# A change to a kernel

A Trainium2 kernel in raw Bass. Each change is traced through the code before it is run; then its result is given, and at the end why.

## The inputs

From the reference program:

~~~python
kernel_name = 'mk_conv_seq_d1_conv_nchw16_5d5294'
~~~

The reference program's inputs, by name, type and shape:

~~~text
x: float32 [16, 16, 197, 768]
L0_conv_down_w: float32 [192, 768]
L0_conv_down_b: float32 [192]
L0_conv_ldw_w: float32 [192, 1, 3, 3]
L0_conv_lpw_w: float32 [192, 192]
L0_conv_lnorm_g: float32 [192]
L0_conv_lnorm_b: float32 [192]
L0_conv_tdw_w: float32 [192, 1, 3]
L0_conv_tpw_w: float32 [192, 192]
L0_conv_tmlp_w1: float32 [384, 192]
L0_conv_tmlp_b1: float32 [384]
L0_conv_tmlp_w2: float32 [192, 384]
L0_conv_tmlp_b2: float32 [192]
L0_conv_tnorm_g: float32 [192]
L0_conv_tnorm_b: float32 [192]
L0_conv_attn_in_w: float32 [576, 192]
L0_conv_attn_in_b: float32 [576]
L0_conv_attn_out_w: float32 [192, 192]
L0_conv_attn_out_b: float32 [192]
L0_conv_aproj_w: float32 [192, 192]
L0_conv_aproj_b: float32 [192]
L0_conv_anorm_g: float32 [192]
L0_conv_anorm_b: float32 [192]
L0_conv_gate_w1: float32 [192, 384]
L0_conv_gate_b1: float32 [192]
L0_conv_gate_w2: float32 [576, 192]
L0_conv_gate_b2: float32 [576]
L0_conv_up_w: float32 [768, 192]
L0_conv_up_b: float32 [768]
L0_conv_cls_w: float32 [768, 192]
L0_conv_cls_b: float32 [768]
~~~

## The kernel

This version passes the check below. Parts that the changes do not touch are left out, as marked.

~~~python
from contextlib import ExitStack
import concourse.bass as bass
from concourse import mybir
F32 = mybir.dt.float32
U32 = mybir.dt.uint32
ACT = mybir.ActivationFunctionType
ALU = mybir.AluOpType
AX = mybir.AxisListType
B, T, SIDE, C, A = 16, 16, 14, 768, 192
HW = SIDE * SIDE
PT = 2 * HW
HA = A // 2
KC = C // 128
PAIRS = T // 2
NPAIR = B * PAIRS
HID = 2 * A
KH = HID // 128
TOPK, HEADS = 8, 4
DH = A // HEADS
NANC = T * TOPK
EPS = 1e-5
PITCH = SIDE + 1
FP = PITCH * PITCH
GUARD = PITCH + 1
ROWS = 2 * SIDE + 1
SPAN = ROWS * PITCH
# ... lines 27 to 40 left out
NSETUP = 2 * A + 2 * HID
CHAIN = {
# ... lines 43 to 49 left out
def after(engine, clip, step):
    steps = CHAIN[engine]
    return clip * len(steps) + (steps.index(step) + 1)
def build(nc, xp, xcls, wdown, w96, wsetup, wcls, w2, aout, v96, v48, v128, consts, out, outcls):
    ds = bass.ds
    with ExitStack() as ctx:
        def sb(name, shape, dt=F32):
            return ctx.enter_context(nc.sbuf_tensor(name, shape, dt))
        def sem(name):
            return ctx.enter_context(nc.semaphore(name))
        WD = sb("WD", [128, KC, A])
        W = sb("W", [HA, NW96])
        W1P = sb("W1P", [HA, 2, HID])
        W2 = sb("W2", [128, KH, A])
        AOUT = sb("AOUT", [DH, HEADS, A])
        VA = sb("VA", [HA, NV96])
        VH = sb("VH", [DH, 3, HEADS])
        VP = sb("VP", [128, KH + 2 * KC])
        CST = sb("CST", [128, 2, 128])
        ONES = sb("ONES", [HA, 128])
        EPSC = sb("EPSC", [HA, 1])
        WARM = sb("WARM", [HA, 1])
        WM = sb("WM", [128, 8])
# ... lines 73 to 78 left out
        LPW, UP, AIN = wt("lpw", A), wt("up", C), wt("attn_in", 3 * A)
        APR, GW1, GW2 = wt("aproj", A), wt("gate1", A), wt("gate2", 3 * A)
        LDW = vec("ldw").rearrange("p (h k) -> p h k", k=9)
        TDW = vec("tdw").rearrange("p (h k) -> p h k", k=3)
        IDENT, MASK = CST[:, 0, :], CST[:, 1, :]
        XA = sb("XA", [128, KC, PT])
        XC = sb("XC", [128, KC, PT])
        PH = sb("PH", [HA, 2, GUARD + 4 * FP + 2])
        DL = sb("DL", [HA, 2, T + 2, HW])
        NRM = sb("NRM", [HA, 4, PAIRS, PT])
        CV = sb("CV", [HA, 2, 2 * FP])
        TV = sb("TV", [HA, 2, PT])
        GL = sb("GL", [HA, 2, PT])
        H1 = sb("H1", [128, KH, PT])
        AD = sb("AD", [HA, 2, PT])
        PD = sb("PD", [HA, 2, 2, PT])
        ADS = sb("ADS", [HA, PT])
        SQ = sb("SQ", [HA, 2, PT])
        SQS = sb("SQS", [HA, 2, PT])
        RY = sb("RY", [HA, 2, PT])
        RT = sb("RT", [HA, 2, PT])
        FT = sb("FT", [HA, 2, PT])
        FU = sb("FU", [HA, 2, 2, PT])
        FS = sb("FS", [HA, 2, B * T])
        MX = sb("MX", [1, 2, TOPK])
        IDN = sb("IDN", [1, 2 * TOPK], U32)
        IDX = sb("IDX", [1, 2 * PAIRS, 2 * TOPK], U32)
        DPS = sb("DPS", [HA, 2, 2, PAIRS])
        G = sb("G", [HA, 2, 2, NANC])
        TOK = sb("TOK", [HA, 2, NANC])
        QH = sb("QH", [DH, HEADS, NANC])
        KHD = sb("KHD", [DH, HEADS, NANC])
        VV = sb("VV", [NANC, A])
        S = sb("S", [NANC, HEADS, NANC])
        ST = sb("ST", [NANC, HEADS, NANC])
        SM = sb("SM", [NANC, 3, HEADS])
        OH = sb("OH", [DH, HEADS, NANC])
        A1 = sb("A1", [HA, 2, NANC])
        A2 = sb("A2", [HA, 2, NANC])
        XCN = sb("XCN", [HA, 2, NANC])
        ASQ = sb("ASQ", [HA, 2, NANC])
        AY = sb("AY", [HA, NANC])
        AT = sb("AT", [HA, NANC])
        Z = sb("Z", [HA, 2, NANC])
        GIN = sb("GIN", [HA, 4])
        GH = sb("GH", [HA, 2])
        GT = sb("GT", [HA, 6])
        GM = sb("GM", [HA, 2])
        GG = sb("GG", [HA, 6])
        GB = sb("GB", [HA, 6])
        GC = sb("GC", [HA, 2])
        PS = ctx.enter_context(nc.psum_tensor("PS", [128, 8, 512], F32))
# ... lines 131 to 141 left out
        delta_ready = sem("delta_ready")
# ... lines 143 to 153 left out
        local_out = sem("local_out")
# ... lines 155 to 158 left out
        w2_done = sem("w2_done")
        trans_out = sem("trans_out")
# ... lines 161 to 170 left out
        scattered = sem("scattered")
# ... lines 172 to 176 left out
        chain_dve = sem("chain_dve")
# ... lines 178 to 183 left out
        WEIGHT_LOADS = 10
# ... lines 185 to 187 left out
        HK = KC // 2
        def halves(bank, n=PT, p=HA):
# ... lines 190 to 202 left out
        def _(sp):
# ... lines 204 to 221 left out
            AHEAD = PAIRS + 2
# ... lines 223 to 244 left out
        def _(pe):
            setup = XC[0:HA].rearrange("p k n -> p (k n)")
            TPW = setup[:, 0:2 * A].rearrange("p (h c) -> p h c", h=2)
# ... lines 248 to 264 left out
            def down_start(s):
                pe.wait_ge(h_ready, KH * s)
            def down_blocks(s, blocks):
                for k in blocks:
                    if k % HK == 0:
                        pe.wait_ge(xa_loaded[k // HK], 16 * s + 16)
                    for m in range(2):
                        mm = nc.tensor.matmul(PS[0:HA, m, 0:PT], WD[:, k, HA * m:HA * m + HA], XA[:, k, :],
                                              start=(k == 0), stop=(k == KC - 1))
                    if k % HK == HK - 1:
                        mm.then_inc(xa_used, 1)
            def down(s):
                down_start(s)
                down_blocks(s, range(KC))
            def local(s):
                pe.wait_ge(conv_gelu, 2 * s + 2)
                pe.wait_ge(trans_out, 2 * s + 1)
                for m in range(2):
                    for h in range(2):
                        mm = nc.tensor.matmul(PS[0:HA, 2 + m, 0:PT], LPW[:, h, HA * m:HA * m + HA], GL[:, h, :],
                                              start=(h == 0), stop=(h == 1))
                mm.then_inc(lpw_done, 1)
            def salience(s):
                pe.wait_ge(abs_summed, s + 1)
                pe.wait_ge(newton_a, s)
                nc.tensor.matmul(PS[0:1, 7, 0:PT], ONES[:, 0:1], ADS[:], start=True, stop=True).then_inc(sal_ready, 1)
            def hidden(s, blocks=range(KH), with_a=True):
                if blocks[0] == 0:
                    pe.wait_ge(tconv_gelu, s + 1)
                    if with_a:
                        pe.wait_ge(ph_ready, 2 * s + 4)
                    pe.wait_ge(newton_a, s + 1)
                for m in blocks:
                    for h in range(2):
                        mm = nc.tensor.matmul(PS[:, (0, 1, 6)[m], 0:PT], W1P[:, h, 128 * m:128 * m + 128], TV[:, h, :],
                                              start=(h == 0), stop=(h == 1))
                    mm.then_inc(w1_done, 1)
            def transition(s):
                pe.wait_ge(local_out, s + 1)
                for k in range(KH):
                    pe.wait_ge(h_ready, KH * s + (KH + k + 1))
                    for m in range(2):
                        mm = nc.tensor.matmul(PS[0:HA, 2 + m, 0:PT], W2[:, k, HA * m:HA * m + HA], H1[:, k, :],
                                              start=(k == 0), stop=(k == KH - 1))
                mm.then_inc(w2_done, 1)
            def stats(s, with_a=True):
                for n in range(2):
                    pe.wait_ge(sq_summed, 2 * s + (n + 2))
                    if n and with_a:
                        pe.wait_ge(topk_step, 5 * s + 10)
                    mm = nc.tensor.matmul(PS[0:HA, 6 + n, 0:PT], ONES[:, 0:HA], SQS[:, n, :], start=True, stop=True)
                mm.then_inc(stats_done, 1)
            def up_block(k, m):
                pe.wait_ge(resid, KC * k + (m + 1))
                for h in range(2):
                    mm = nc.tensor.matmul(PS[:, 4 + m % 2, 0:PT], UP[:, h, 128 * m:128 * m + 128],
                                          FU[:, k & 1, h, :], start=(h == 0), stop=(h == 1))
                mm.then_inc(up_done, 1)
            def up(k):
                pe.wait_ge(scattered, k + 2)
                for m in range(KC):
                    up_block(k, m)
            def up_after_chain(k, c):
                pe.wait_ge(scattered, k + 2)
                for m, step in ((0, "gate2"), (1, "newton1")):
                    pe.wait_ge(chain_dve, after("dve", c, step))
                    up_block(k, m)
                for m in range(2, KC):
                    up_block(k, m)
            def heads(c):
                if not isinstance(c, int) or c:
                    pe.wait_ge(resid, KC * PAIRS * c - (KC - 2))
                pe.wait_ge(chain_dve, after("dve", c, "tok"))
                for part in range(2):
                    for hd in range(HEADS):
                        col = part * A + hd * DH
                        for h in range(2):
                            mm = nc.tensor.matmul(PS[0:DH, 4 + part, hd * NANC:(hd + 1) * NANC], AIN[:, h, col:col + DH],
                                                  TOK[:, h, :], start=(h == 0), stop=(h == 1))
                mm.then_inc(chain_pe, 1)
            def values(c):
                pe.wait_ge(chain_dve, after("dve", c, "q"))
                for h in range(2):
                    mm = nc.tensor.matmul(PS[:, 4, 0:A], TOK[:, h, :], AIN[:, h, 2 * A:3 * A], start=(h == 0), stop=(h == 1))
                mm.then_inc(chain_pe, 1)
            def scores(c):
                pe.wait_ge(chain_dve, after("dve", c, "k"))
                for hd in range(HEADS):
                    mm = nc.tensor.matmul(PS[:, 5, hd * NANC:(hd + 1) * NANC], QH[:, hd, :], KHD[:, hd, :], start=True, stop=True)
                mm.then_inc(chain_pe, 1)
            def turn(c):
                pe.wait_ge(chain_act, after("act", c, "v"))
                pe.wait_ge(chain_dve, after("dve", c, "prob"))
                for hd in range(HEADS):
                    mm = nc.tensor.transpose(PS[:, 4, hd * NANC:(hd + 1) * NANC], S[:, hd, :], IDENT)
                mm.then_inc(chain_pe, 1)
            def mix(c):
                pe.wait_ge(chain_dve, after("dve", c, "turned"))
                for hd in range(HEADS):
                    mm = nc.tensor.matmul(PS[0:DH, 5, hd * NANC:(hd + 1) * NANC], VV[:, hd * DH:(hd + 1) * DH], ST[:, hd, :],
                                          start=True, stop=True)
                mm.then_inc(chain_pe, 1)
            def attn_out(c):
                pe.wait_ge(chain_dve, after("dve", c, "mixed"))
                for m in range(2):
                    for hd in range(HEADS):
                        mm = nc.tensor.matmul(PS[0:HA, 4, m * NANC:(m + 1) * NANC], AOUT[:, hd, HA * m:HA * m + HA],
                                              OH[:, hd, :], start=(hd == 0), stop=(hd == HEADS - 1))
                mm.then_inc(chain_pe, 1)
            def anchors(c):
                pe.wait_ge(chain_dve, after("dve", c, "out"))
                for m in range(2):
                    for h in range(2):
                        mm = nc.tensor.matmul(PS[0:HA, 5, m * NANC:(m + 1) * NANC], APR[:, h, HA * m:HA * m + HA],
                                              A1[:, h, :], start=(h == 0), stop=(h == 1))
                mm.then_inc(chain_pe, 1)
            def mean_gate1(c):
                pe.wait_ge(chain_dve, after("dve", c, "ap_scaled"))
                for h in range(2):
                    nc.tensor.matmul(PS[0:HA, 4, 0:NANC], ONES[:, 0:HA], A2[:, h, :], start=(h == 0), stop=(h == 1))
                for m in range(2):
                    for q in range(4):
                        mm = nc.tensor.matmul(PS[0:HA, 4, 256 + m:257 + m], GW1[:, q, HA * m:HA * m + HA],
                                              GIN[:, q:q + 1], start=(q == 0), stop=(q == 3))
                mm.then_inc(chain_pe, 1)
            def anchor_var(c):
                pe.wait_ge(chain_act, after("act", c, "square"))
                for h in range(2):
                    mm = nc.tensor.matmul(PS[0:HA, 5, 0:NANC], ONES[:, 0:HA], ASQ[:, h, :], start=(h == 0), stop=(h == 1))
                mm.then_inc(chain_pe, 1)
            def gate2(c):
                pe.wait_ge(chain_act, after("act", c, "gelu"))
                for q in range(6):
                    for h in range(2):
                        mm = nc.tensor.matmul(PS[0:HA, 4, 300 + q:301 + q], GW2[:, h, HA * q:HA * q + HA], GH[:, h:h + 1],
                                              start=(h == 0), stop=(h == 1))
                mm.then_inc(chain_pe, 1)
            def upper_half(s):
                local(s - 1)
                hidden(s - 1, (0,))
                salience(s)
                hidden(s - 1, (1, 2))
                transition(s - 1)
            def first_pair(b):
                s, c = b * PAIRS, b - 1
                down_start(s)
                down_blocks(s, (0, 1, 2))
                heads(c)
                down_blocks(s, (3,))
                values(c)
                scores(c)
                down_blocks(s, (4, 5))
                turn(c)
                stats(s - 2)
                mix(c)
                local(s - 1)
                attn_out(c)
                hidden(s - 1, (0,))
                anchors(c)
                salience(s)
                hidden(s - 1, (1, 2))
                mean_gate1(c)
                transition(s - 1)
                anchor_var(c)
                gate2(c)
            def other_pairs(b):
                with pe.Fori(1, PAIRS) as j:
                    s = b * PAIRS + j
                    k = s - (PAIRS + 1)
                    down_start(s)
                    down_blocks(s, (0, 1))
                    pe.wait_ge(scattered, k + 2)
                    for m in range(4):
                        up_block(k, m)
                        if m == 1:
                            stats(s - 2)
                        if m < 3:
                            down_blocks(s, (m + 2,))
                    down_blocks(s, (5,))
                    up_block(k, 4)
                    up_block(k, 5)
                    upper_half(s)
            down(0)
            salience(0)
# ... lines 449 to 451 left out
                down(j)
                stats(j - 2)
                upper_half(j)
            first_pair(1)
            with pe.Fori(2, B) as b:
                other_pairs(b - 1)
                first_pair(b)
                up_after_chain((b - 1) * PAIRS - 1, b - 1)
            other_pairs(B - 1)
            s, c = NPAIR, B - 1
            heads(c)
            values(c)
            scores(c)
            stats(s - 2, False)
            turn(c)
            local(s - 1)
            mix(c)
            hidden(s - 1, (0, 1, 2), False)
            attn_out(c)
            transition(s - 1)
            anchors(c)
            mean_gate1(c)
            stats(s - 1, False)
            anchor_var(c)
            gate2(c)
            up_after_chain(s - PAIRS - 1, c)
            with pe.Fori(NPAIR - PAIRS, NPAIR) as k:
                up(k)
            pe.wait_ge(cls_loaded, 32)
            pe.wait_ge(cls_mean, 1)
            WC = XC[0:HA].rearrange("p k n -> p (k n)")[:, 0:2 * C].rearrange("p (h n) -> p h n", h=2)
            for m in range(KC):
                pe.wait_ge(resid, KC * NPAIR + 2)
                if m >= 2:
                    pe.wait_ge(cls_out, m - 1)
# ... lines 487 to 491 left out
        def _(act):
# ... lines 493 to 498 left out
            def take_ph(s, j):
                act.wait_ge(xa_used, 2 * s + 4)
                hold(act, delta_ready, 2 * s)
                for h in range(2):
                    nc.scalar.activation(window(PH, h, ph_base(j & 1)),
                                         PS[0:HA, h, 0:PT].rearrange("p (f r c) -> p f r c", f=2, c=SIDE),
                                         ACT.Identity, bias=vec("down_b")[:, h:h + 1]).then_inc(ph_ready, 1)
            def take_abs(s, b, j):
                act.wait_ge(delta_ready, 2 * s + 2)
                hold(act, abs_summed, s)
                for h in range(2):
                    nc.scalar.activation(AD[:, h, :], DL[:, h, ds(2 * j + 1, 2), :].rearrange("p f n -> p (f n)"), ACT.Abs,
                                         accum_out=DPS[:, h, b & 1, ds(j, 1)]).then_inc(abs_ready, 1)
            def take_local(s, j):
                act.wait_ge(lpw_done, s + 1)
                hold(act, fused, s + 1)
                nc.scalar.activation(NRM[:, 0:2, j, :], halves(2), ACT.Identity).then_inc(local_out, 1)
                act.wait_ge(local_out, s + 1)
                hold(act, sq_summed, 2 * s + 1)
                nc.scalar.activation(SQ[:], NRM[:, 0:2, j, :], ACT.Square).then_inc(sq_ready, 1)
            def tconv_gelu_of(s):
                act.wait_ge(tconv_taps, 6 * s + 6)
                nc.scalar.activation(TV[:], TV[:], ACT.Gelu).then_inc(tconv_gelu, 1)
            def hidden_gelus(s):
                act.wait_ge(w2_done, s + 1)
                for m in range(KH):
                    act.wait_ge(w1_done, KH * s + (m + 2))
                    nc.scalar.activation(H1[:, m, :], PS[:, (0, 1, 6)[m], 0:PT], ACT.Gelu,
                                         bias=VP[:, m:m + 1]).then_inc(h_ready, 1)
            def take_transition(s, j):
                hold(act, w2_done, s + 2)
                for h in range(2):
                    nc.scalar.activation(NRM[:, 2 + h, j, :], PS[0:HA, 2 + h, 0:PT], ACT.Identity,
                                         bias=vec("mlp_b2")[:, h:h + 1]).then_inc(trans_out, 1)
                act.wait_ge(trans_out, 2 * s + 3)
                hold(act, sq_summed, 2 * s + 2)
                nc.scalar.activation(SQ[:], NRM[:, 2:4, j, :], ACT.Square).then_inc(sq_ready, 1)
            def conv_gelus(s):
                act.wait_ge(conv_taps, 18 * s + 18)
                act.wait_ge(lpw_done, s)
                for h in range(2):
                    nc.scalar.activation(GL[:, h, :].rearrange("p (f r c) -> p f r c", f=2, c=SIDE),
                                         window(CV, h, 0), ACT.Gelu).then_inc(conv_gelu, 1)
            def gelu_table():
                nc.scalar.activation(WARM[:], EPSC[:], ACT.Gelu)
            def rsqrts(s):
                act.wait_ge(stats_done, s + 2)
                act.wait_ge(normed, s + 1)
                act.wait_ge(normed_trans, s + 1)
                nc.scalar.activation(RY[:], halves(6), ACT.Abs_reciprocal_sqrt, bias=EPSC[:]).then_inc(rs_first, 1)
                act.wait_ge(rs_first, s + 1)
                nc.scalar.activation(RT[:], RY[:], ACT.Square).then_inc(rs_square, 1)
# ... lines 551 to 555 left out
            def take_values(c):
                act.wait_ge(chain_pe, after("pe", c, "v"))
                nc.scalar.activation(VV[:], PS[:, 4, 0:A], ACT.Identity).then_inc(chain_act, 1)
            def attn_exp(c):
                act.wait_ge(chain_dve, after("dve", c, "shifted"))
                nc.scalar.activation(S[:], S[:], ACT.Exp).then_inc(chain_act, 1)
            def anchor_squares(c):
                act.wait_ge(chain_dve, after("dve", c, "centred"))
                nc.scalar.activation(ASQ[:], XCN[:], ACT.Square).then_inc(chain_act, 1)
            def gate_gelu(c):
                act.wait_ge(chain_dve, after("dve", c, "gate1"))
                nc.scalar.activation(GH[:], GH[:], ACT.Gelu).then_inc(chain_act, 1)
            def gate_exp(c):
                act.wait_ge(chain_dve, after("dve", c, "gshift"))
                nc.scalar.activation(GT[:], GT[:], ACT.Exp).then_inc(chain_act, 1)
            def anchor_rsqrt(c):
                act.wait_ge(chain_pe, after("pe", c, "var"))
                nc.scalar.activation(AY[:], PS[0:HA, 5, 0:NANC], ACT.Abs_reciprocal_sqrt, bias=EPSC[:]).then_inc(chain_act, 1)
                act.wait_ge(chain_act, after("act", c, "rsqrt"))
                nc.scalar.activation(AT[:], AY[:], ACT.Square).then_inc(chain_act, 1)
            def first_pair(b):
                s, c = b * PAIRS, b - 1
                take_values(c)
                attn_exp(c)
                take_ph(s, 0)
                rsqrts(s - 2)
                conv_gelus(s - 1)
                take_abs(s, b, 0)
                tconv_gelu_of(s - 1)
                take_local(s - 1, PAIRS - 1)
                hidden_gelus(s - 1)
                anchor_squares(c)
                gate_gelu(c)
                take_transition(s - 1, PAIRS - 1)
                gate_exp(c)
                anchor_rsqrt(c)
                act.wait_ge(chain_dve, after("dve", c, "const2"))
                weigh(s - PAIRS, 0)
            def pair(s, b, j):
                take_ph(s, j)
                conv_gelus(s - 1)
                take_abs(s, b, j)
                tconv_gelu_of(s - 1)
                take_local(s - 1, j - 1)
                hidden_gelus(s - 1)
                take_transition(s - 1, j - 1)
            def other_pairs(b):
                with act.Fori(1, PAIRS) as j:
                    s = b * PAIRS + j
                    weigh(s - PAIRS, j)
                    rsqrts(s - 2)
                    gelu_table()
                    pair(s, b, j)
# ... lines 609 to 625 left out
            take_local(s - 1, PAIRS - 1)
            hidden_gelus(s - 1)
            take_transition(s - 1, PAIRS - 1)
            anchor_squares(c)
            gate_gelu(c)
            rsqrts(s - 1)
            gate_exp(c)
            anchor_rsqrt(c)
            act.wait_ge(chain_dve, after("dve", c, "const2"))
            with act.Fori(0, PAIRS) as j:
                weigh(NPAIR - PAIRS + j, j)
        @block.gpsimd
        def _(pool):
# ... lines 639 to 644 left out
            def sum_abs(s):
                pool.wait_ge(abs_ready, 2 * s + 2)
                pool.wait_ge(sal_ready, s)
                nc.gpsimd.tensor_tensor(ADS[:], AD[:, 0, :], AD[:, 1, :], ALU.add).then_inc(abs_summed, 1)
            def sum_squares(s, n):
                pool.wait_ge(sq_ready, 2 * s + (n + 1))
                pool.wait_ge(stats_done, s + 1)
                nc.gpsimd.tensor_tensor(SQS[:, n, :], SQ[:, 0, :], SQ[:, 1, :], ALU.add).then_inc(sq_summed, 1)
            def tokens(k):
                for f in range(2):
# ... lines 655 to 675 left out
            def first_pair(b):
                s = b * PAIRS
                sum_abs(s)
                sum_squares(s - 1, 0)
                norm_transition(s - 2, PAIRS - 2)
                gather(s, b, 0)
                sum_squares(s - 1, 1)
                scatter(s - PAIRS, 0)
            def other_pairs(b):
                with pool.Fori(1, PAIRS) as j:
                    s = b * PAIRS + j
                    scatter(s - PAIRS, j)
                    sum_abs(s)
                    sum_squares(s - 1, 0)
                    norm_transition(s - 2, (j + (PAIRS - 2)) & (PAIRS - 1))
                    gather(s, b, j)
                    sum_squares(s - 1, 1)
# ... lines 693 to 716 left out
        def _(dve):
# ... lines 718 to 740 left out
            def delta(s, b, j):
                dve.wait_ge(ph_ready, 2 * s + 2)
                here = ph_base(j & 1)
                before = here if isinstance(j, int) and j == 0 else ph_base(1 - (j & 1)) + FP
                for f, prev in ((0, before), (1, here)):
                    v.tensor_tensor(DL[:, :, ds(2 * j + 1 + f, 1), :].rearrange("p h f (r c) -> p h (f r) c", c=SIDE),
                                    frame2(PH, here + f * FP), frame2(PH, prev), ALU.subtract).then_inc(delta_ready, 1)
            def anchor_source(s, j):
                dve.wait_ge(gathered, s)
                for f in range(2):
                    dve.wait_ge(delta_ready, 2 * s + (f + 1))
                    v.tensor_tensor(PD[:, s & 1, :, f * HW:(f + 1) * HW].rearrange("p h (r c) -> p h r c", c=SIDE),
                                    frame2(PH, ph_base(j & 1) + f * FP),
                                    DL[:, :, ds(2 * j + 1 + f, 1), :].rearrange("p h f (r c) -> p h (f r) c", c=SIDE),
                                    ALU.add).then_inc(ph_delta, 1)
            def tconv(s, j, taps, with_a=True):
                for k in taps:
                    if k == 0:
                        dve.wait_ge(w1_done, KH * s + 1)
                        dve.wait_ge(delta_ready, 2 * s + 2)
                    if k == 2 and with_a:
                        dve.wait_ge(delta_ready, 2 * s + 4)
                    for h in range(2):
                        src = DL[:, h, ds(2 * j + k, 2), :].rearrange("p f n -> p (f n)")
                        if k == 0:
# ... lines 766 to 770 left out
                        tap.then_inc(tconv_taps, 1)
            def conv_taps_of(s, j, first, last):
                for step in range(first, last):
                    k, h = step // 2, step % 2
                    src = rows(PH, h, ph_base(j & 1) + (k // 3 - 1) * PITCH + (k % 3 - 1))
                    dst = rows(CV, h, 0)
                    if k == 0:
                        if h == 0:
                            dve.wait_ge(conv_gelu, 2 * s)
                        tap = v.tensor_scalar(dst, src, LDW[:, h, 0:1], None, ALU.mult)
                    else:
                        dve.wait_ge(conv_taps, 18 * s + (step - 1))
                        tap = v.scalar_tensor_tensor(out=dst, in0=src, scalar=LDW[:, h, k:k + 1], in1=dst,
                                                     op0=ALU.mult, op1=ALU.add)
                    tap.then_inc(conv_taps, 1)
            def frame_sums(k):
                dve.wait_ge(scattered, k + 2)
                v.tensor_reduce(FS[:, :, ds(2 * k, 2)], FU[:, k & 1, :, :].rearrange("p h (f n) -> p h f n", f=2), AX.X, ALU.add).then_inc(frames_summed, 1)
            def residual(k, m):
                dve.wait_ge(up_done, KC * k + (m + 1 + 2 * KC))
                if m % HK == 0:
                    dve.wait_ge(xc_loaded[m // HK], 16 * k + 16)
                v.scalar_tensor_tensor(out=XC[:, m, :], in0=PS[:, 4 + m % 2, 0:PT], scalar=VP[:, KH + m:KH + m + 1],
                                       in1=XC[:, m, :], op0=ALU.add, op1=ALU.add).then_inc(resid, 1)
            def topk(s):
                hold(dve, sal_ready, s + 1)
                for f in range(2):
                    sal = PS[0:1, 7, f * HW:(f + 1) * HW]
                    v.max(MX[:, f, :], sal).then_inc(topk_step, 1)
                for f in range(2):
                    sal = PS[0:1, 7, f * HW:(f + 1) * HW]
                    hold(dve, topk_step, 5 * s + 2)
                    v.max_index(IDN[:, f * TOPK:(f + 1) * TOPK], MX[:, f, :], sal).then_inc(topk_step, 1)
                dve.wait_ge(topk_step, 5 * s + 4)
                v.tensor_copy(IDX[0:1, s & (2 * PAIRS - 1), :], IDN[:]).then_inc(topk_step, 1)
            def fuse(k, j):
                dve.wait_ge(up_done, KC * k + KC)
                dve.wait_ge(frames_summed, k + 1)
                for h in range(2):
                    dve.wait_ge(weighted, 2 * k + (h + 1))
                    last = v.scalar_tensor_tensor(out=FU[:, k & 1, h, :], in0=NRM[:, h, j, :], scalar=GG[:, h:h + 1],
                                                  in1=FT[:, h, :], op0=ALU.mult, op1=ALU.add)
                last.then_inc(fused, 1)
            def newton_start(s):
                dve.wait_ge(rs_square, s + 1)
                v.scalar_tensor_tensor(out=RT[:], in0=halves(6), scalar=EPSC[:], in1=RT[:],
                                       op0=ALU.add, op1=ALU.mult).then_inc(newton_a, 1)
            def newton_end(s, j):
                dve.wait_ge(newton_a, s + 2)
                v.tensor_scalar(RT[:], RT[:], -0.5, 1.5, ALU.mult, ALU.add).then_inc(newton_b, 1)
                dve.wait_ge(newton_b, s + 1)
                v.tensor_tensor(RY[:], RY[:], RT[:], ALU.mult).then_inc(newton_c, 1)
                dve.wait_ge(newton_c, s + 1)
                at = NRM[:, 0:2, j, :]
                v.tensor_tensor(at, at, RY[:, 0:1, :].to_broadcast([HA, 2, PT]), ALU.mult).then_inc(normed, 1)
            def link(instruction, c, step):
                instruction.then_inc(chain_dve, 1)
                dve.wait_ge(chain_dve, after("dve", c, step))
            def clip_delta(c):
                link(v.tensor_reduce(GIN[:, 0:2], DPS[:, :, c & 1, :], AX.X, ALU.add), c, "dp")
                link(v.tensor_scalar(GIN[:, 0:2], GIN[:, 0:2], 1.0 / (T * HW), None, ALU.mult), c, "dp_scaled")
                dve.wait_ge(gathered, PAIRS * c + (PAIRS + 1))
                link(v.tensor_copy(TOK[:], G[:, c & 1, :, :]), c, "tok")
            def take_heads(c):
                dve.wait_ge(chain_pe, after("pe", c, "qk"))
                for part, dst, step in ((0, QH, "q"), (1, KHD, "k")):
                    link(v.tensor_tensor(dst[:], PS[0:DH, 4 + part, 0:HEADS * NANC].rearrange("p (h n) -> p h n", h=HEADS),
                                         VH[:, part, :].unsqueeze(2).to_broadcast([DH, HEADS, NANC]), ALU.add), c, step)
            def softmax_top(c):
                dve.wait_ge(chain_pe, after("pe", c, "scores"))
                link(v.scalar_tensor_tensor(out=S[:], in0=PS[:, 5, 0:HEADS * NANC].rearrange("p (h n) -> p h n", h=HEADS),
                                            scalar=float(DH) ** -0.5,
                                            in1=MASK.unsqueeze(1).to_broadcast([NANC, HEADS, NANC]),
                                            op0=ALU.mult, op1=ALU.add), c, "masked")
                link(v.tensor_reduce(SM[:, 0, :], S[:], AX.X, ALU.max), c, "max")
                link(v.tensor_tensor(S[:], S[:], SM[:, 0, :].unsqueeze(2).to_broadcast([NANC, HEADS, NANC]),
                                     ALU.subtract), c, "shifted")
            def softmax_end(c):
                dve.wait_ge(chain_act, after("act", c, "exp"))
                link(v.tensor_reduce(SM[:, 1, :], S[:], AX.X, ALU.add), c, "sum")
                link(v.reciprocal(SM[:, 2, :], SM[:, 1, :]), c, "recip")
                link(v.tensor_tensor(S[:], S[:], SM[:, 2, :].unsqueeze(2).to_broadcast([NANC, HEADS, NANC]),
                                     ALU.mult), c, "prob")
            def take_turned(c):
                dve.wait_ge(chain_pe, after("pe", c, "turned"))
                link(v.tensor_copy(ST[:], PS[:, 4, 0:HEADS * NANC].rearrange("p (h n) -> p h n", h=HEADS)), c, "turned")
            def take_mixed(c):
                dve.wait_ge(chain_pe, after("pe", c, "mixed"))
                link(v.tensor_tensor(OH[:], PS[0:DH, 5, 0:HEADS * NANC].rearrange("p (h n) -> p h n", h=HEADS),
                                     VH[:, 2, :].unsqueeze(2).to_broadcast([DH, HEADS, NANC]), ALU.add), c, "mixed")
            def take_projected(c, bank, dst, bias, step):
                dve.wait_ge(chain_pe, after("pe", c, step))
                link(v.tensor_tensor(dst[:], PS[0:HA, bank, 0:2 * NANC].rearrange("p (h n) -> p h n", h=2),
                                     vec(bias).unsqueeze(2).to_broadcast([HA, 2, NANC]), ALU.add), c, step)
            def take_anchors(c):
                take_projected(c, 5, A2, "proj_b", "anchor")
                link(v.tensor_reduce(GIN[:, 2:4], A2[:], AX.X, ALU.add), c, "ap")
                link(v.tensor_scalar(GIN[:, 2:4], GIN[:, 2:4], 1.0 / NANC, None, ALU.mult), c, "ap_scaled")
            def centre(c):
                dve.wait_ge(chain_pe, after("pe", c, "mean_gate1"))
                link(v.tensor_tensor(XCN[:], A2[:], PS[0:HA, 4, 0:NANC].unsqueeze(1).to_broadcast([HA, 2, NANC]),
                                     ALU.subtract), c, "centred")
                link(v.tensor_tensor(GH[:], vec("gate_b1"), PS[0:HA, 4, 256:258], ALU.add), c, "gate1")
            three = [HA, 3, 2]
            g3 = GT[:].rearrange("p (g h) -> p g h", h=2)
            def gates_top(c):
                dve.wait_ge(chain_pe, after("pe", c, "gate2"))
                link(v.tensor_tensor(GT[:], vec("gate_b2"), PS[0:HA, 4, 300:306], ALU.add), c, "gate2")
                link(v.tensor_tensor(GM[:], GT[:, 0:2], GT[:, 2:4], ALU.max), c, "gmax1")
                link(v.tensor_tensor(GM[:], GM[:], GT[:, 4:6], ALU.max), c, "gmax2")
                link(v.tensor_tensor(g3, g3, GM[:].unsqueeze(1).to_broadcast(three), ALU.subtract), c, "gshift")
            def gates_end(c):
                dve.wait_ge(chain_act, after("act", c, "gate_exp"))
                link(v.tensor_tensor(GM[:], GT[:, 0:2], GT[:, 2:4], ALU.add), c, "gsum1")
                link(v.tensor_tensor(GM[:], GM[:], GT[:, 4:6], ALU.add), c, "gsum2")
                link(v.reciprocal(GM[:], GM[:]), c, "grecip")
                link(v.tensor_tensor(g3, g3, GM[:].unsqueeze(1).to_broadcast(three), ALU.mult), c, "gates")
                link(v.tensor_tensor(GG[:], GT[:], vec("gain"), ALU.mult), c, "gains")
                link(v.tensor_tensor(GB[:], GT[:], vec("beta"), ALU.mult), c, "betas")
                link(v.tensor_tensor(GC[:], GB[:, 0:2], GB[:, 2:4], ALU.add), c, "const1")
                link(v.tensor_tensor(GC[:], GC[:], GB[:, 4:6], ALU.add), c, "const2")
            def anchor_norm(c):
                dve.wait_ge(chain_act, after("act", c, "rsqrt_sq"))
                link(v.scalar_tensor_tensor(out=AT[:], in0=PS[0:HA, 5, 0:NANC], scalar=EPSC[:], in1=AT[:],
                                            op0=ALU.add, op1=ALU.mult), c, "newton1")
                link(v.tensor_scalar(AT[:], AT[:], -0.5, 1.5, ALU.mult, ALU.add), c, "newton2")
                link(v.tensor_tensor(AY[:], AY[:], AT[:], ALU.mult), c, "newton3")
                dve.wait_ge(scattered, PAIRS * c + 1)
                link(v.tensor_tensor(Z[:], XCN[:], AY[:].unsqueeze(1).to_broadcast([HA, 2, NANC]), ALU.mult), c, "znorm")
                link(v.tensor_tensor(Z[:], Z[:], GG[:, 4:6].unsqueeze(2).to_broadcast([HA, 2, NANC]), ALU.mult), c, "z")
            def first_pair(b, with_up):
                s, c = b * PAIRS, b - 1
                conv_taps_of(s - 1, 1, 0, 7)
                clip_delta(c)
                take_heads(c)
                conv_taps_of(s - 1, 1, 7, 9)
                softmax_top(c)
                conv_taps_of(s - 1, 1, 9, 11)
                softmax_end(c)
                conv_taps_of(s - 1, 1, 11, 13)
                take_turned(c)
                conv_taps_of(s - 1, 1, 13, 16)
                take_mixed(c)
                conv_taps_of(s - 1, 1, 16, 18)
                take_projected(c, 4, A1, "out_b", "out")
                tconv(s - 1, PAIRS - 1, (0, 1))
                newton_start(s - 2)
                delta(s, b, 0)
                tconv(s - 1, PAIRS - 1, (2,))
                take_anchors(c)
                anchor_source(s, 0)
                centre(c)
                newton_end(s - 2, PAIRS - 2)
                gates_top(c)
                topk(s)
                gates_end(c)
                anchor_norm(c)
                fuse(s - PAIRS, 0)
                if with_up:
                    for m in range(KC):
                        residual(s - PAIRS - 1, m)
                    frame_sums(s - PAIRS - 1)
            def other_pairs(b):
                with dve.Fori(1, PAIRS) as j:
                    s = b * PAIRS + j
                    k = s - (PAIRS + 1)
                    conv_taps_of(s - 1, j - 1, 0, 10)
                    for m in range(4):
                        if m == 1:
                            fuse(s - PAIRS, j)
                        residual(k, m)
                        conv_taps_of(s - 1, j - 1, 2 * m + 10, 2 * m + 12)
                    newton_start(s - 2)
                    tconv(s - 1, j - 1, (0, 1))
                    delta(s, b, j)
                    tconv(s - 1, j - 1, (2,))
                    residual(k, 4)
                    residual(k, 5)
                    anchor_source(s, j)
                    frame_sums(k)
                    newton_end(s - 2, (j + (PAIRS - 2)) & (PAIRS - 1))
                    topk(s)
# ... lines 953 to 976 left out
            clip_delta(c)
            take_heads(c)
            softmax_top(c)
            softmax_end(c)
            newton_start(s - 2)
            take_turned(c)
            conv_taps_of(s - 1, 1, 0, 18)
            tconv(s - 1, PAIRS - 1, (0, 1, 2), False)
            take_mixed(c)
            newton_end(s - 2, PAIRS - 2)
            take_projected(c, 4, A1, "out_b", "out")
            take_anchors(c)
            centre(c)
            newton_start(s - 1)
            newton_end(s - 1, PAIRS - 1)
            gates_top(c)
            gates_end(c)
            anchor_norm(c)
            fuse(NPAIR - PAIRS, 0)
            for m in range(KC):
                residual(NPAIR - PAIRS - 1, m)
            frame_sums(NPAIR - PAIRS - 1)
            with dve.Fori(1, PAIRS) as j:
                k = NPAIR - PAIRS + j
                fuse(k, j)
# ... lines 1002 to 1006 left out
            frame_sums(NPAIR - 1)
            dve.wait_ge(frames_summed, NPAIR + 2)
            v.tensor_scalar(FS[:], FS[:], 1.0 / HW, None, ALU.mult).then_inc(cls_mean, 1)
            XK = XA[:].rearrange("p k n -> p (k n)")[:, 0:KC * B * T].rearrange("p (k n) -> p k n", k=KC)
            dve.wait_ge(cls_loaded, 32)
            for m in range(KC):
                dve.wait_ge(cls_mm, m + 1)
                v.scalar_tensor_tensor(out=XK[:, m, :], in0=PS[:, 4 + m % 2, 0:B * T],
                                       scalar=VP[:, KH + KC + m:KH + KC + m + 1], in1=XK[:, m, :],
                                       op0=ALU.add, op1=ALU.add).then_inc(cls_out, 1)
def kernel(**inputs):
    import numpy as np
# ... lines 1019 to 1052 left out
    args = [nc.dram_tensor(k, v.shape, F32, kind="ExternalInput").ap() for k, v in arrays.items()]
    args.append(nc.dram_tensor("out", (NPAIR, 128, KC, PT), F32, kind="ExternalOutput").ap())
    args.append(nc.dram_tensor("outcls", (128, KC * B * T), F32, kind="ExternalOutput").ap())
# ... lines 1056 to 1061 left out
~~~

## The check

Each version is built for the chip and then run in the instruction-level simulator with its race detector on. The run must end, and the outputs must be finite and agree with the reference within bounds. A version can fail by a data race, a semaphore race, a deadlock, NaN or inf, wrong values, a read of memory that it has not written, or a refusal by the build. The simulator fills memory that was never written with NaN and refuses most reads of bytes that still belong to an earlier tile.

## Change 1, to the kernel above

~~~diff
--- before.py
+++ after.py
@@ -299,14 +299,16 @@
                         mm = nc.tensor.matmul(PS[:, (0, 1, 6)[m], 0:PT], W1P[:, h, 128 * m:128 * m + 128], TV[:, h, :],
                                               start=(h == 0), stop=(h == 1))
                     mm.then_inc(w1_done, 1)
-            def transition(s):
-                pe.wait_ge(local_out, s + 1)
-                for k in range(KH):
+            def transition(s, blocks=range(KH)):
+                if blocks[0] == 0:
+                    pe.wait_ge(local_out, s + 1)
+                for k in blocks:
                     pe.wait_ge(h_ready, KH * s + (KH + k + 1))
                     for m in range(2):
                         mm = nc.tensor.matmul(PS[0:HA, 2 + m, 0:PT], W2[:, k, HA * m:HA * m + HA], H1[:, k, :],
                                               start=(k == 0), stop=(k == KH - 1))
-                mm.then_inc(w2_done, 1)
+                if blocks[-1] == KH - 1:
+                    mm.then_inc(w2_done, 1)
             def stats(s, with_a=True):
                 for n in range(2):
                     pe.wait_ge(sq_summed, 2 * s + (n + 2))
@@ -314,23 +316,20 @@
                         pe.wait_ge(topk_step, 5 * s + 10)
                     mm = nc.tensor.matmul(PS[0:HA, 6 + n, 0:PT], ONES[:, 0:HA], SQS[:, n, :], start=True, stop=True)
                 mm.then_inc(stats_done, 1)
-            def up_block(k, m):
+            def up_block(k, m, bank=4):
                 pe.wait_ge(resid, KC * k + (m + 1))
                 for h in range(2):
-                    mm = nc.tensor.matmul(PS[:, 4 + m % 2, 0:PT], UP[:, h, 128 * m:128 * m + 128],
+                    mm = nc.tensor.matmul(PS[:, bank + m % 2, 0:PT], UP[:, h, 128 * m:128 * m + 128],
                                           FU[:, k & 1, h, :], start=(h == 0), stop=(h == 1))
                 mm.then_inc(up_done, 1)
             def up(k):
                 pe.wait_ge(scattered, k + 2)
                 for m in range(KC):
                     up_block(k, m)
-            def up_after_chain(k, c):
-                pe.wait_ge(scattered, k + 2)
-                for m, step in ((0, "gate2"), (1, "newton1")):
-                    pe.wait_ge(chain_dve, after("dve", c, step))
-                    up_block(k, m)
-                for m in range(2, KC):
-                    up_block(k, m)
+            def up_in_chain(k, m):
+                if m == 0:
+                    pe.wait_ge(trans_out, 2 * k + (2 * PAIRS + 3))
+                up_block(k, m, 2)
             def heads(c):
                 if not isinstance(c, int) or c:
                     pe.wait_ge(resid, KC * PAIRS * c - (KC - 2))
@@ -405,28 +404,39 @@
                 salience(s)
                 hidden(s - 1, (1, 2))
                 transition(s - 1)
-            def first_pair(b):
+            def chain_end(c, with_up=True):
+                k = c * PAIRS - 1
+                ups = (lambda blocks: [up_in_chain(k, m) for m in blocks]) if with_up else (lambda blocks: None)
+                attn_out(c)
+                if with_up:
+                    pe.wait_ge(scattered, k + 2)
+                ups((0,))
+                anchors(c)
+                ups((1,))
+                mean_gate1(c)
+                ups((2,))
+                anchor_var(c)
+                gate2(c)
+                ups((3, 4, 5))
+            def first_pair(b, with_up=True):
                 s, c = b * PAIRS, b - 1
                 down_start(s)
-                down_blocks(s, (0, 1, 2))
+                down_blocks(s, (0, 1, 2, 3))
                 heads(c)
-                down_blocks(s, (3,))
+                stats(s - 2)
+                down_blocks(s, (4,))
                 values(c)
                 scores(c)
-                down_blocks(s, (4, 5))
-                turn(c)
-                stats(s - 2)
-                mix(c)
+                down_blocks(s, (5,))
                 local(s - 1)
-                attn_out(c)
                 hidden(s - 1, (0,))
-                anchors(c)
                 salience(s)
                 hidden(s - 1, (1, 2))
-                mean_gate1(c)
-                transition(s - 1)
-                anchor_var(c)
-                gate2(c)
+                turn(c)
+                transition(s - 1, (0,))
+                mix(c)
+                transition(s - 1, (1, 2))
+                chain_end(c, with_up)
             def other_pairs(b):
                 with pe.Fori(1, PAIRS) as j:
                     s = b * PAIRS + j
@@ -434,15 +444,15 @@
                     down_start(s)
                     down_blocks(s, (0, 1))
                     pe.wait_ge(scattered, k + 2)
-                    for m in range(4):
+                    up_block(k, 0)
+                    down_blocks(s, (2,))
+                    up_block(k, 1)
+                    stats(s - 2)
+                    down_blocks(s, (3,))
+                    up_block(k, 2)
+                    down_blocks(s, (4, 5))
+                    for m in (3, 4, 5):
                         up_block(k, m)
-                        if m == 1:
-                            stats(s - 2)
-                        if m < 3:
-                            down_blocks(s, (m + 2,))
-                    down_blocks(s, (5,))
-                    up_block(k, 4)
-                    up_block(k, 5)
                     upper_half(s)
             down(0)
             salience(0)
@@ -452,29 +462,23 @@
                 down(j)
                 stats(j - 2)
                 upper_half(j)
-            first_pair(1)
+            first_pair(1, False)
             with pe.Fori(2, B) as b:
                 other_pairs(b - 1)
                 first_pair(b)
-                up_after_chain((b - 1) * PAIRS - 1, b - 1)
             other_pairs(B - 1)
             s, c = NPAIR, B - 1
             heads(c)
             values(c)
             scores(c)
             stats(s - 2, False)
+            local(s - 1)
             turn(c)
-            local(s - 1)
+            hidden(s - 1, (0, 1, 2), False)
             mix(c)
-            hidden(s - 1, (0, 1, 2), False)
-            attn_out(c)
             transition(s - 1)
-            anchors(c)
-            mean_gate1(c)
             stats(s - 1, False)
-            anchor_var(c)
-            gate2(c)
-            up_after_chain(s - PAIRS - 1, c)
+            chain_end(c)
             with pe.Fori(NPAIR - PAIRS, NPAIR) as k:
                 up(k)
             pe.wait_ge(cls_loaded, 32)
@@ -575,18 +579,19 @@
                 nc.scalar.activation(AT[:], AY[:], ACT.Square).then_inc(chain_act, 1)
             def first_pair(b):
                 s, c = b * PAIRS, b - 1
+                rsqrts(s - 2)
                 take_values(c)
-                attn_exp(c)
+                gelu_table()
                 take_ph(s, 0)
-                rsqrts(s - 2)
                 conv_gelus(s - 1)
                 take_abs(s, b, 0)
                 tconv_gelu_of(s - 1)
+                attn_exp(c)
                 take_local(s - 1, PAIRS - 1)
                 hidden_gelus(s - 1)
+                take_transition(s - 1, PAIRS - 1)
                 anchor_squares(c)
                 gate_gelu(c)
-                take_transition(s - 1, PAIRS - 1)
                 gate_exp(c)
                 anchor_rsqrt(c)
                 act.wait_ge(chain_dve, after("dve", c, "const2"))
@@ -594,8 +599,8 @@
             def pair(s, b, j):
                 take_ph(s, j)
                 conv_gelus(s - 1)
+                tconv_gelu_of(s - 1)
                 take_abs(s, b, j)
-                tconv_gelu_of(s - 1)
                 take_local(s - 1, j - 1)
                 hidden_gelus(s - 1)
                 take_transition(s - 1, j - 1)
@@ -626,9 +631,9 @@
             take_local(s - 1, PAIRS - 1)
             hidden_gelus(s - 1)
             take_transition(s - 1, PAIRS - 1)
+            rsqrts(s - 1)
             anchor_squares(c)
             gate_gelu(c)
-            rsqrts(s - 1)
             gate_exp(c)
             anchor_rsqrt(c)
             act.wait_ge(chain_dve, after("dve", c, "const2"))
@@ -759,7 +764,7 @@
                         dve.wait_ge(w1_done, KH * s + 1)
                         dve.wait_ge(delta_ready, 2 * s + 2)
                     if k == 2 and with_a:
-                        dve.wait_ge(delta_ready, 2 * s + 4)
+                        dve.wait_ge(delta_ready, 2 * s + 3)
                     for h in range(2):
                         src = DL[:, h, ds(2 * j + k, 2), :].rearrange("p f n -> p (f n)")
                         if k == 0:
@@ -786,11 +791,11 @@
             def frame_sums(k):
                 dve.wait_ge(scattered, k + 2)
                 v.tensor_reduce(FS[:, :, ds(2 * k, 2)], FU[:, k & 1, :, :].rearrange("p h (f n) -> p h f n", f=2), AX.X, ALU.add).then_inc(frames_summed, 1)
-            def residual(k, m):
+            def residual(k, m, bank=4):
                 dve.wait_ge(up_done, KC * k + (m + 1 + 2 * KC))
                 if m % HK == 0:
                     dve.wait_ge(xc_loaded[m // HK], 16 * k + 16)
-                v.scalar_tensor_tensor(out=XC[:, m, :], in0=PS[:, 4 + m % 2, 0:PT], scalar=VP[:, KH + m:KH + m + 1],
+                v.scalar_tensor_tensor(out=XC[:, m, :], in0=PS[:, bank + m % 2, 0:PT], scalar=VP[:, KH + m:KH + m + 1],
                                        in1=XC[:, m, :], op0=ALU.add, op1=ALU.add).then_inc(resid, 1)
             def topk(s):
                 hold(dve, sal_ready, s + 1)
@@ -898,51 +903,60 @@
                 dve.wait_ge(scattered, PAIRS * c + 1)
                 link(v.tensor_tensor(Z[:], XCN[:], AY[:].unsqueeze(1).to_broadcast([HA, 2, NANC]), ALU.mult), c, "znorm")
                 link(v.tensor_tensor(Z[:], Z[:], GG[:, 4:6].unsqueeze(2).to_broadcast([HA, 2, NANC]), ALU.mult), c, "z")
+            def chain_end(c, with_up=True):
+                def add(*blocks):
+                    for m in blocks:
+                        if with_up:
+                            residual(c * PAIRS - 1, m, 2)
+                take_projected(c, 4, A1, "out_b", "out")
+                add(0)
+                take_anchors(c)
+                add(1)
+                centre(c)
+                add(2)
+                gates_top(c)
+                add(3)
+                gates_end(c)
+                anchor_norm(c)
+                fuse(c * PAIRS, 0)
+                add(4, 5)
+                if with_up:
+                    frame_sums(c * PAIRS - 1)
             def first_pair(b, with_up):
                 s, c = b * PAIRS, b - 1
-                conv_taps_of(s - 1, 1, 0, 7)
+                conv_taps_of(s - 1, 1, 0, 11)
                 clip_delta(c)
+                conv_taps_of(s - 1, 1, 11, 13)
                 take_heads(c)
-                conv_taps_of(s - 1, 1, 7, 9)
+                conv_taps_of(s - 1, 1, 13, 18)
                 softmax_top(c)
-                conv_taps_of(s - 1, 1, 9, 11)
-                softmax_end(c)
-                conv_taps_of(s - 1, 1, 11, 13)
-                take_turned(c)
-                conv_taps_of(s - 1, 1, 13, 16)
-                take_mixed(c)
-                conv_taps_of(s - 1, 1, 16, 18)
-                take_projected(c, 4, A1, "out_b", "out")
+                newton_start(s - 2)
                 tconv(s - 1, PAIRS - 1, (0, 1))
-                newton_start(s - 2)
                 delta(s, b, 0)
                 tconv(s - 1, PAIRS - 1, (2,))
-                take_anchors(c)
                 anchor_source(s, 0)
-                centre(c)
                 newton_end(s - 2, PAIRS - 2)
-                gates_top(c)
+                softmax_end(c)
                 topk(s)
-                gates_end(c)
-                anchor_norm(c)
-                fuse(s - PAIRS, 0)
-                if with_up:
-                    for m in range(KC):
-                        residual(s - PAIRS - 1, m)
-                    frame_sums(s - PAIRS - 1)
+                take_turned(c)
+                take_mixed(c)
+                chain_end(c, with_up)
             def other_pairs(b):
                 with dve.Fori(1, PAIRS) as j:
                     s = b * PAIRS + j
                     k = s - (PAIRS + 1)
                     conv_taps_of(s - 1, j - 1, 0, 10)
-                    for m in range(4):
-                        if m == 1:
-                            fuse(s - PAIRS, j)
-                        residual(k, m)
-                        conv_taps_of(s - 1, j - 1, 2 * m + 10, 2 * m + 12)
+                    residual(k, 0)
+                    conv_taps_of(s - 1, j - 1, 10, 12)
+                    fuse(s - PAIRS, j)
+                    residual(k, 1)
+                    conv_taps_of(s - 1, j - 1, 12, 15)
+                    residual(k, 2)
+                    conv_taps_of(s - 1, j - 1, 15, 18)
                     newton_start(s - 2)
                     tconv(s - 1, j - 1, (0, 1))
                     delta(s, b, j)
+                    residual(k, 3)
                     tconv(s - 1, j - 1, (2,))
                     residual(k, 4)
                     residual(k, 5)
@@ -982,20 +996,11 @@
             take_turned(c)
             conv_taps_of(s - 1, 1, 0, 18)
             tconv(s - 1, PAIRS - 1, (0, 1, 2), False)
+            newton_end(s - 2, PAIRS - 2)
             take_mixed(c)
-            newton_end(s - 2, PAIRS - 2)
-            take_projected(c, 4, A1, "out_b", "out")
-            take_anchors(c)
-            centre(c)
             newton_start(s - 1)
             newton_end(s - 1, PAIRS - 1)
-            gates_top(c)
-            gates_end(c)
-            anchor_norm(c)
-            fuse(NPAIR - PAIRS, 0)
-            for m in range(KC):
-                residual(NPAIR - PAIRS - 1, m)
-            frame_sums(NPAIR - PAIRS - 1)
+            chain_end(c)
             with dve.Fori(1, PAIRS) as j:
                 k = NPAIR - PAIRS + j
                 fuse(k, j)
~~~

### Trace

**Step 1. The hunks, in order.**
- PE `transition(s, blocks)`: splits into block groups. Banks 2/3, `local_out`, `h_ready`, `w2_done`.
- PE `up_block(..., bank=4)` and new `up_in_chain`, which replaces `up_after_chain`: banks 2/3, waits on `trans_out` and `resid`. The `chain_dve` waits on "gate2" and "newton1" go.
- PE `chain_end` and `first_pair`: new order of `heads`, `stats`, `values`, `scores`, `local`, `hidden`, `turn`, `mix`, ups.
- PE `other_pairs`: `down_blocks` move ahead of `up_block(k, 3)`.
- PE tail: `local(s - 1)` goes before `turn(c)`, `hidden` before `mix`, `stats(s - 1)` before `chain_end`.
- ACT `first_pair`: `rsqrts` first, `attn_exp` later, `take_transition` earlier. `pair`: `tconv_gelu_of` before `take_abs`. Tail: `rsqrts(s - 1)` earlier.
- DVE `tconv` tap 2: wait lowered from `2 * s + 4` to `2 * s + 3`.
- DVE `residual(..., bank=4)`, new `chain_end`, and reordered `first_pair`, `other_pairs` and tail.

**Step 2. Split transition.** For `(0,)` then `(1, 2)`, `start` holds at k=0, `stop` at k=2, and `w2_done` rises once. Between the parts come only `mix` (bank 5) and its waits, so nothing clears the bits of banks 2/3. One group stays open per bank.

**Step 3. Does `up_in_chain` overwrite a transition result still being read?** Take b=2: c=1, s=16, k=7. The wait is `trans_out` >= 14+19 = 33. `local(s)` uses `2*s+1` = 33 for the same condition, namely both activations of `take_transition(15)`. Banks 2/3 are free then. Block 2 waits `resid` >= 42+3 = 45. With the offset of 2 implied by `heads`, residual(7,0) brings it to 45. This closes.

**Step 4. Are banks 2/3 free for the next `local(16)`?** Before it, `up_block(8, 0)` waits `resid` >= 49 (residual(7,4) done) and `up_block(8, 1)` waits 50 (residual(7,5) done). Both precede `upper_half`. Banks 4/5 are also safe there: residual(7,4) is issued after `gates_top` and `anchor_norm`, whose `link` waits close their reads.

**Step 5. Tap 2 of `tconv`.** `tconv(s-1, j-1, (2,))` reads DL slots 2j and 2j+1. `delta(s)` with f=0 writes slot 2j+1 and raises `delta_ready` to 2s+1, which equals 2(s-1)+3. Slot 2j+2 is not read. At j'=7 the slots are 16 and 17, untouched by `delta(s, b, 0)`. The lower wait covers every byte read; the omitted tap lines use the same `src`.

**Step 6. `first_pair`, PE against DVE and ACT, b=2, s=16.** PE `heads` waits "tok". DVE runs taps 0–10, `clip_delta`, taps 11–12, `take_heads`, taps 13–17, then `softmax_top`. PE `values` and `scores` need only "q" and "k". `down_blocks(s, (5,))` releases `take_ph`. `local(15)` waits `conv_gelu` >= 32, and all 18 taps come before `softmax_top` on DVE, so it gets there. `softmax_end` waits for `attn_exp`, which follows `tconv_gelu_of`; its taps come earlier on DVE. `topk(16)` waits on `salience(16)`, which PE issues before `turn`. `turn` needs "prob" and `mix` needs "turned", both reachable. No cycle in this block.

**Step 7. `stats(s - 2)` moved earlier.** Bank 6 was last read by `hidden_gelus(14)`; `down_start(16)` waited `h_ready` >= 48, which is that point. Bank 7 is covered by `topk_step` >= 80, the end of topk(15). Closed.

**Step 8. `chain_end` interleave.** PE: attn_out, up0, anchors, up1, mean_gate1, up2, var, gate2, up3–5. DVE: out, res0, anchors, res1, centre, res2, gates_top, res3, gates_end, norm, fuse, res4, res5. up2 needs res0, up3 needs res1, up4 needs res2 and up5 needs res3. `fuse(8, 0)` writes FU[0], while up(7) reads FU[1]. The chain counts keep their order on all three engines.

**Step 9. `other_pairs`.** `residual(k, 3)` now follows `delta(s)`, which needs `ph_ready`, hence down block 5. PE issues block 5 before `up_block(k, 3)`, and that block needs only residual(k,1). This runs on.

**Step 10. The tail, s=128, c=15.** The new PE order is `heads`, `values`, `scores`, `stats(126)`, `local(127)`, `turn(15)`. Does `local(127)` get its operand before `turn` is issued?

`local(127)` first does `pe.wait_ge(conv_gelu, 2 * s + 2)`, so >= 256. That count comes from `conv_gelus(127)`, which waits `conv_taps` >= 18*127+18 = 2304.

The last 18 of those come from `conv_taps_of(s - 1, 1, 0, 18)` in the DVE tail. The printed tail order is `clip_delta`, `take_heads`, `softmax_top`, `softmax_end`, `newton_start(s - 2)`, `take_turned(c)`, then those taps. `take_turned` begins with `dve.wait_ge(chain_pe, after("pe", c, "turned"))`, which only `turn(15)` raises.

**Step 11. Could an offset or another increment break this?** `conv_taps_of` step 0 waits `conv_gelu` >= 2s', which is exactly what pair s'-1 leaves, so `conv_gelu` has no spare increments. In step 2 and later the wait is `18*s + (step-1)`, consistent with a count of 18 per pair and no head start. Counted that way, pairs 0 to 126 leave `conv_taps` at 2286 and `conv_gelu` at 254. The left-out DVE lines 953 to 976 stand before `clip_delta`, and the context line still puts all 18 taps of pair 127 after `take_turned`.

"turned" cannot be met early either: `chain_pe` rises in program order on PE, and `scores` is the last increment before the block. Before the change PE had `turn(c)` ahead of `local(s - 1)`, so DVE was released first.

The cycle is PE at `local(127)` → ACT `conv_gelus(127)` → DVE taps of 127 → DVE `take_turned(15)` → PE `turn(15)`, which sits behind `local(127)`. The Trainium skill's hang page names an unsatisfiable set of semaphore waits as a usual cause of a hang.

**Step 12. Remaining tail.** `rsqrts(127)` ahead of `anchor_squares` and `stats(127)` after `transition` match `newton_start(s - 1)` before `chain_end`. The Pool tail and ACT lines 609–625 are left out and do not decide this.

**Step 13. Weighing.** The bank 2/3 reuse, the lowered tap wait and the loop reorders close. The tail cycle uses only printed lines and holds on every schedule. No earlier race or bad value was found. The forecast is that the clips run through and the kernel then stops in the last attention chain, with PE, ACT and DVE waiting on each other.

Verdict before the run: it deadlocks (chance of passing: 3 in 100).

### Result

The version deadlocked.

~~~text
DeadlockException: Deadlock detected!
simulate(): machine quiescent with 6 timeline(s) still parked — deadlock:
  Core 0: ACT waits for DVE, DVE waits for PE, PE waits for ACT.
  The program has branches, so an instruction said to be still to come may never run.
  Core 0: ACT is stuck at I-2049 (EventSemaphore, just before kernel.py:544): conv_taps (Sem121) is 2286 and must be >= 2304. DVE I-8405 (TensorScalarPtr, kernel.py:785) would add 1, but comes 2 instructions after I-8402, where DVE is stuck; 17 more instructions would add to it.
  Core 0: DVE is stuck at I-8402 (TensorCopy, kernel.py:861): chain_pe (Sem147) is 153 and must be >= 154. PE I-1107 (Matmult, kernel.py:358) would add 1, but comes 9 instructions after I-1097, where PE is stuck; 6 more instructions would add to it.
  Core 0: PE is stuck at I-1097 (EventSemaphore, just before kernel.py:284): conv_gelu (Sem122) is 254 and must be >= 256. ACT I-2050 (Activation, kernel.py:544) would add 1, but comes 2 instructions after I-2049, where ACT is stuck; 1 more instruction would add to it.
  Core 0: PL is stuck at I-5911 (EventSemaphore, just before kernel.py:657): sq_ready (Sem127) is 254 and must be >= 255. ACT I-2061 (Activation, kernel.py:522) would add 1, but comes 8 instructions after I-2049, where ACT is stuck; 1 more instruction would add to it.
  Core 0: SP is stuck at I-8703 (FusedRegOps, just before kernel.py:221): resid (Sem146) is 716 and must be >= 719. DVE I-8473 (TensorScalarPtr, kernel.py:798) would add 1, but comes 38 instructions after I-8402, where DVE is stuck; 17 more instructions would add to it.
~~~

## Trying a fix

Steps 10 and 11 found this cycle: PE holds at conv_gelu 254 of 256, ACT at conv_taps 2286 of 2304, DVE at chain_pe 153 of 154. The repair must issue the tail's `turn(c)` before `local(s - 1)`; the other reorders can stay.

~~~diff
--- before.py
+++ after.py
@@ -473,6 +473,6 @@
             scores(c)
             stats(s - 2, False)
+            turn(c)
             local(s - 1)
-            turn(c)
             hidden(s - 1, (0, 1, 2), False)
             mix(c)
~~~

`turn` needs "prob", which DVE passed before it stopped, so "turned" can rise and release the 18 taps. `local`, `hidden` and `transition` then need nothing from `take_mixed`, and `mix` needs only "turned". The new risk lies behind the old stop: `rsqrts(127)` and the Pool tail, partly left out, and the hand-over from banks 2/3 back to 4/5. The counts close there, with `trans_out` 257 and `resid` 721, so a pass is likely. Chance of passing: 90 in 100.

The patched version passed the check.

The pass confirms that the patch cures the cycle and that the tail then runs through; the patched version was not run on a chip. It gives up the tail's swap of `local(s - 1)` and `turn(c)`. "The repair must issue" is too strong: the tail's `conv_taps_of(s - 1, 1, 0, 18)` could instead precede `take_turned(c)` on DVE, which also breaks the cycle by the printed lines. The other tail reorders passed together and were not tested one by one.

## Why change 1 failed

The rule comes from the code and the message: each queue stops at an unmet wait, and the instructions that would raise its count lie behind other stopped waits. DVE already issued `take_turned(c)` ahead of the 18 taps in the passing kernel; PE's `turn(c)` before `local(s - 1)` protected that order. A chip would hang too, for the reason that step 11 takes from the skill.

The trace in hindsight. The forecast was right; steps 10 and 11 decided it. The inference in step 11 that neither semaphore has a head start is confirmed. Step 10 placed `conv_gelus(127)` on ACT although its call lies in left-out lines; the message shows ACT stopped there, and shows DVE already past `softmax_end`, so the exponential was issued earlier. Step 13 is therefore wrong that the tail cycle uses only printed lines: the call of `conv_gelus(127)` is left out, and only the message shows it. Steps 3 and 4 use offsets set in left-out code. The failing run reached the tail with no race reported. The patched version ran the rest of the tail and passed, which fits step 12 and shows no second fault.

To carry over. When blocks on one engine's queue are swapped in a loop body and in a separate tail, retrace the tail by itself: for each wait moved ahead of a block, check that neither its producers on the other engines, nor the instructions that those producers wait for in turn, stand behind a wait on that very block.
